# A change to a kernel

A Trainium2 kernel in Tile for eight cores. Each change is traced through the code before it is run; then its result is given, and at the end why.

## The inputs

From the reference program:

~~~python
kernel_name = 'mk_seq_preln_d1_jaxref_r8_6ce528'
_drawn_inputs = setup_float32
def setup_float32(seed: int=0):
    np.random.seed(seed)
    _w = jnp.asarray
    def _L0_attn_setup():
        import jax, jax.numpy as jnp
        import numpy as np
        key = jax.random.key(0)
        ks = jax.random.split(key, 5)
        B, S, D = (1, 512, 256)
        H, Dh = (16, 128)
        scale = 1.0 / np.sqrt(D).astype(np.float32)
        return {'x': jax.random.normal(ks[0], (B, S, D), dtype=jnp.float32), 'W_K': jax.random.normal(ks[1], (H, Dh, D), dtype=jnp.float32) * scale, 'W_Q': jax.random.normal(ks[2], (H, Dh, D), dtype=jnp.float32) * scale, 'W_V': jax.random.normal(ks[3], (H, Dh, D), dtype=jnp.float32) * scale, 'W_O': jax.random.normal(ks[4], (D, H * Dh), dtype=jnp.float32) * scale}
    _L0_attn_in = _L0_attn_setup()
    def _L0_ffn_setup():
        import jax, jax.numpy as jnp
        import numpy as np
        EPS = 1e-08
        def _quantize(w):
            gamma = jnp.mean(jnp.abs(w))
            return jnp.clip(jnp.round(w / (gamma + EPS)), -1.0, 1.0)
        def _bitlinear(x, w):
            return jnp.matmul(x, _quantize(w).T)
        key = jax.random.key(0)
        k1, k2, k3, k4 = jax.random.split(key, 4)
        d, h = (256, 704)
        x = jax.random.normal(k1, (4, 256, d), dtype=jnp.float32)
        w1 = jax.random.normal(k2, (h, d), dtype=jnp.float32)
        w2 = jax.random.normal(k3, (h, d), dtype=jnp.float32)
        w3 = jax.random.normal(k4, (d, h), dtype=jnp.float32)
        return {'x': x, 'w1': w1, 'w2': w2, 'w3': w3}
    _L0_ffn_in = _L0_ffn_setup()
    _d = {'L0_attn_x': _L0_attn_in['x'], 'L0_attn_W_K': _L0_attn_in['W_K'], 'L0_attn_W_Q': _L0_attn_in['W_Q'], 'L0_attn_W_V': _L0_attn_in['W_V'], 'L0_attn_W_O': _L0_attn_in['W_O'], 'L0_ffn_w1': _L0_ffn_in['w1'], 'L0_ffn_w2': _L0_ffn_in['w2'], 'L0_ffn_w3': _L0_ffn_in['w3']}
    _x0 = _d['L0_attn_x']
    _d['L0_attn_x'] = jax.random.normal(jax.random.fold_in(jax.random.key(0), 1), (4, 1024, 256), dtype=_x0.dtype)
    del _x0
    return _d
def setup_float32(seed=0):
    import zlib
    import numpy as np
    out = dict(_drawn_inputs(seed))
    spreads = {}
    factors = {}
    for name, (base, spread) in spreads.items():
        noise = np.random.default_rng([zlib.crc32(name.encode()), seed]).standard_normal(out[name].shape)
        drawn = base * np.exp(spread * noise) if base else spread * noise
        out[name] = jnp.asarray(drawn.astype(out[name].dtype))
    for name, factor in factors.items():
        out[name] = (out[name] * factor).astype(out[name].dtype)
    return out
def setup_inputs():
    return {k: jnp.asarray(v).astype(jnp.bfloat16) for k, v in setup_float32(0).items()}
~~~

## The kernel

This version passes the check below.

~~~python
from concourse import mybir
import concourse.bass as bass
from concourse.libnrt import (
    PhysicalAddress,
    get_dma_mask_from_physical,
    logical_to_physical_core_id,
)
BF = mybir.dt.bfloat16
F32 = mybir.dt.float32
ACTF = mybir.ActivationFunctionType
OP = mybir.AluOpType
AX = mybir.AxisListType
POOL = mybir.EngineType.Pool
GROUP = [list(range(8))]
def input_shard_spec():
    return {
        "L0_attn_x": (("core_a", "core_b"), None, None),
        "L0_attn_W_K": ("hbm", None, None),
        "L0_attn_W_Q": ("hbm", None, None),
        "L0_attn_W_V": ("hbm", None, None),
        "L0_attn_W_O": (None, "hbm"),
    }
def route(arm, rank):
    logical = arm.logical - arm.logical % 8 + rank
    phys = logical_to_physical_core_id(logical, arm.node_id_4, trn_type="TRN2")
    pa = PhysicalAddress.from_phys(phys, node_id=arm.node_id_4)
    return pa.pnc, pa.rid, get_dma_mask_from_physical(arm.pa.phys, phys)
def bits(mask, n=16):
    out = 0
    for e in range(16):
        if mask >> e & 1 and n:
            out |= 1 << e
            n -= 1
    return out
def popcount(mask):
    return bin(mask).count("1")
def kernel(tc, ins, outs):
    nc = tc.nc
    x, wk, wq, wv, wo = (ins["L0_attn_" + k] for k in ("x", "W_K", "W_Q", "W_V", "W_O"))
    w1, w2, w3 = (ins["L0_ffn_" + k] for k in ("w1", "w2", "w3"))
    out = outs[0]
    H = 8
    HID = 704
    KO = [0, 128, 256, 384, 512, 576]
    with (
        tc.sbuf_pool(name="const", bufs=1) as cp,
        tc.sbuf_pool(name="work", bufs=2) as wp,
        tc.sbuf_pool(name="probs", bufs=12) as pp,
        tc.psum_pool(name="ps_s", bufs=2) as ps_s,
        tc.psum_pool(name="ps_z", bufs=2) as ps_z,
        tc.psum_pool(name="ps_m", bufs=2) as ps_m,
    ):
        xs = cp.tile([128, 8, 256], BF, name="xs")
        xv = x[0].rearrange("(t p) d -> p t d", p=128)
        for i in range(4):
            nc.scalar.dma_start(out=xs[:, 2 * i : 2 * i + 2, :], in_=xv[:, 2 * i : 2 * i + 2, :])
        wqT = cp.tile([128, 2, H * 128], BF, name="wqT")
        wkT = cp.tile([128, 2, H * 128], BF, name="wkT")
        wvT = cp.tile([128, 2, H * 128], BF, name="wvT")
        woT = cp.tile([128, H, 256], BF, name="woT")
        w1T = cp.tile([128, 2, HID], BF, name="w1T")
        w2T = cp.tile([128, 2, HID], BF, name="w2T")
        w3T = cp.tile([128, 6, 256], BF, name="w3T")
        for src, dst in ((wq, wqT), (wk, wkT), (wv, wvT)):
            flat = src.rearrange("h p d -> (h p) d")
            for c in range(2):
                nc.sync.dma_start(out=dst[:, c, :], in_=flat[:, c * 128 : c * 128 + 128], transpose=True)
        for h in range(H):
            nc.sync.dma_start(out=woT[:, h, :], in_=wo[:, h * 128 : h * 128 + 128], transpose=True)
        for src, dst in ((w1, w1T), (w2, w2T)):
            for c in range(2):
                nc.sync.dma_start(out=dst[:, c, :], in_=src[:, c * 128 : c * 128 + 128], transpose=True)
        for k in range(6):
            nc.sync.dma_start(out=w3T[:, k, :], in_=w3[:, KO[k] : KO[k] + 128], transpose=True)
        nc.gpsimd.memset(w3T[0:64, 5, :], 0.0)
        par_s = nc.sync.partition_id() % 2
        par_pe = nc.tensor.partition_id() % 2
        xm = cp.tile([128, 4, 256], BF, name="xm")
        xmv = x[0].rearrange("(c h p) d -> h p c d", h=2, p=128)
        nc.sync.dma_start(
            out=xm[:], in_=xmv[bass.ds(par_s, 1), :, :, :].rearrange("o p c d -> (o p) c d")
        )
        ident = cp.tile([128, 128], BF, name="ident")
        nc.gpsimd.memset(ident[:], 1.0)
        nc.gpsimd.affine_select(
            out=ident[:], in_=ident[:], pattern=[[-1, 128]], compare_op=OP.is_equal,
            fill=0.0, base=0, channel_multiplier=1,
        )
        ones_f = cp.tile([128, 128], F32, name="ones_f")
        nc.vector.memset(ones_f[:], 1.0)
        mhalf = cp.tile([128, 4], F32, name="mhalf")
        nc.vector.memset(mhalf[:], -0.5)
        qk = cp.tile([128, H, 2, 1024], BF, name="qk")
        V = cp.tile([128, 8, H, 130], BF, name="V")
        nc.gpsimd.memset(V[:, :, :, 128:130], 1.0)
        xT = cp.tile([128, 2, 1024], BF, name="xT")
        gat = cp.tile([128, 4, 8, 256], BF, name="gat")
        nc.gpsimd.memset(gat[:], 0.0)
        recv = cp.tile([128, 4, 256], BF, name="recv")
        send = cp.tile([128, 4, 256], BF, name="send")
        def layernorm(src, dst, n):
            mv = wp.tile([128, n, 2], F32, name="mv", tag=f"mv{n}")
            for t in range(n):
                st = wp.tile([128, 6], F32, name="st", tag="st", bufs=4)
                nc.vector.bn_stats(st[:], src[:, t, :])
                nc.vector.bn_aggr(mv[:, t, :], st[:])
            rs = wp.tile([128, n], F32, name="rs", tag=f"rs{n}")
            ve = wp.tile([128, n], F32, name="ve", tag=f"ve{n}")
            nc.vector.tensor_scalar(out=ve[:], in0=mv[:, :, 1], scalar1=1e-5, scalar2=None, op0=OP.add)
            nc.gpsimd.tensor_tensor(out=rs[:], in0=ve[:], in1=mhalf[:, 0:n], op=OP.pow)
            for t in range(n):
                nc.vector.tensor_scalar(
                    out=dst[:, t, :], in0=src[:, t, :], scalar1=mv[:, t, 0:1],
                    scalar2=rs[:, t : t + 1], op0=OP.subtract, op1=OP.mult,
                )
        xh = cp.tile([128, 8, 256], BF, name="xh")
        def ln_tokens(i):
            layernorm(xs[:, 2 * i : 2 * i + 2, :], xh[:, 2 * i : 2 * i + 2, :], 2)
            pt = ps_m.tile([128, 2, 2, 128], BF, name="pt", tag="m")
            for t in range(2):
                for c in range(2):
                    nc.tensor.transpose(pt[:, c, t, :], xh[:, 2 * i + t, c * 128 : c * 128 + 128], ident[:])
            nc.vector.tensor_copy(
                xT[:, :, 256 * i : 256 * i + 256].rearrange("p c (t q) -> p c t q", t=2), pt[:]
            )
        evac_n = [0]
        def evac(o, i):
            evac_n[0] += 1
            if evac_n[0] % 2:
                nc.scalar.copy(o, i)
            else:
                nc.vector.tensor_copy(o, i)
        def proj(half, big):
            ts = slice(half * 512, half * 512 + 512)
            for h in range(H):
                hs = slice(h * 128, h * 128 + 128)
                if big:
                    p = ps_s.tile([128, 2, 512], F32, name="p", tag="s")
                    for w, wT in enumerate((wqT, wkT)):
                        for c in range(2):
                            nc.tensor.matmul(p[:, w, :], wT[:, c, hs], xT[:, c, ts], start=c == 0, stop=c == 1)
                    evac(qk[:, h, :, ts], p[:])
                else:
                    for w, wT in enumerate((wqT, wkT)):
                        p = ps_m.tile([128, 512], F32, name="pm", tag="m")
                        for c in range(2):
                            nc.tensor.matmul(p[:], wT[:, c, hs], xT[:, c, ts], start=c == 0, stop=c == 1)
                        evac(qk[:, h, w, ts], p[:])
            for t in range(half * 4, half * 4 + 4):
                if big:
                    p = ps_s.tile([128, 2, 512], F32, name="p", tag="s")
                for g in range(2):
                    gs = slice(g * 512, g * 512 + 512)
                    o = p[:, g, :] if big else ps_m.tile([128, 512], F32, name="pm", tag="m")[:]
                    for c in range(2):
                        nc.tensor.matmul(o, xT[:, c, t * 128 : t * 128 + 128], wvT[:, c, gs], start=c == 0, stop=c == 1)
                    if not big:
                        evac(V[:, t, g * 4 : g * 4 + 4, 0:128], o.rearrange("p (h e) -> p h e", h=4))
                if big:
                    evac(V[:, t, :, 0:128], p[:].rearrange("p g (h e) -> p (g h) e", h=4))
        SC = 1.0 / float(128.0) ** 0.5
        def attention(c, zT):
            q0 = c * 256
            for hp in range(H // 2):
                zn = wp.tile([128, 2, 2, 128], BF, name="zn", tag="zn", bufs=3)
                for hh in range(2):
                    h = hp * 2 + hh
                    pieces = [(j, q0, 256) for j in range(2 * c + 1)] + [(2 * c + 1, q0 + 128, 128)]
                    where = {}
                    for g0 in range(0, len(pieces), 4):
                        grp = pieces[g0 : g0 + 4]
                        w = sum(p[2] for p in grp)
                        s = ps_s.tile([128, 1024], F32, name="s", tag="s")
                        e = pp.tile([128, 1024], BF, name="e", tag="e")
                        off = 0
                        for j, qs, n in grp:
                            nc.tensor.matmul(
                                s[:, off : off + n], qk[:, h, 1, j * 128 : j * 128 + 128],
                                qk[:, h, 0, qs : qs + n], start=True, stop=True,
                            )
                            where[j] = (e, off, qs)
                            off += n
                        nc.scalar.activation(e[:, 0:w], s[:, 0:w], ACTF.Exp, scale=SC)
                        for j, qs, n in grp:
                            if j >= 2 * c:
                                o = where[j][1]
                                nc.gpsimd.affine_select(
                                    out=e[:, o : o + 128], in_=e[:, o : o + 128], pattern=[[1, 128]],
                                    compare_op=OP.is_ge, fill=0.0, base=0, channel_multiplier=-1,
                                )
                    z = ps_z.tile([128, 2, 130], F32, name="z", tag="z")
                    for t in range(2):
                        n = 2 * c + t + 1
                        for j in range(n):
                            e, off, qs = where[j]
                            o = off + q0 + t * 128 - qs
                            nc.tensor.matmul(
                                z[:, t, 0:129], e[:, o : o + 128], V[:, j, h, 0:129],
                                start=j == 0, stop=j == n - 1,
                            )
                    rz = wp.tile([128, 2, 1], F32, name="rz", tag="rz", bufs=4)
                    nc.vector.reciprocal(rz[:], z[:, :, 128:129])
                    nc.vector.tensor_tensor(
                        out=zn[:, hh, :, :], in0=z[:, :, 0:128],
                        in1=rz[:].to_broadcast([128, 2, 128]), op=OP.mult,
                    )
                pt = ps_m.tile([128, 2, 2, 128], BF, name="pt", tag="m")
                for hh in range(2):
                    for t in range(2):
                        nc.tensor.transpose(pt[:, hh, t, :], zn[:, hh, t, :], ident[:])
                nc.vector.tensor_copy(
                    zT[:, 2 * hp : 2 * hp + 2, :], pt[:].rearrange("p a t q -> p a (t q)")
                )
        def project_out(c, zT):
            p = ps_m.tile([128, 2, 256], F32, name="po", tag="m")
            for s in (1, 0):
                off = par_pe * 128 if s == 0 else (1 - par_pe) * 128
                for h in range(H):
                    nc.tensor.matmul(
                        p[:, s, :], zT[:, h, bass.ds(off, 128)], woT[:, h, :],
                        start=h == 0, stop=h == H - 1,
                    )
            nc.vector.tensor_copy(send[:, c, :], p[:, 1, :])
            a = wp.tile([128, 256], F32, name="a", tag="a", bufs=4)
            nc.vector.tensor_tensor(out=a[:], in0=p[:, 0, :], in1=xm[:, c, :], op=OP.add)
            return a
        def quantize():
            sums = cp.tile([128, 3], F32, name="sums")
            junk = cp.tile([128, 6 * 256], BF, name="junk")
            views = [w1T[:].rearrange("p c n -> p (c n)"), w2T[:].rearrange("p c n -> p (c n)"), w3T[:].rearrange("p c n -> p (c n)")]
            for i, v in enumerate(views):
                n = v.shape[1]
                nc.scalar.activation(junk[:, 0:n], v, ACTF.Abs, accum_out=sums[:, i : i + 1])
            tot = ps_m.tile([128, 3], F32, name="tot", tag="m")
            nc.tensor.matmul(tot[:], ones_f[:], sums[:], start=True, stop=True)
            th = cp.tile([128, 2, 3], F32, name="th")
            for i, sgn in enumerate((0.5, -0.5)):
                nc.vector.tensor_scalar(
                    out=th[:, i, :], in0=tot[:], scalar1=sgn / (HID * 256.0), scalar2=sgn * 1e-8,
                    op0=OP.mult, op1=OP.add,
                )
            for i, v in enumerate(views):
                n = v.shape[1]
                lo = cp.tile([128, 6 * 256], BF, name=f"lo{i}")
                nc.vector.tensor_scalar(out=lo[:, 0:n], in0=v, scalar1=th[:, 1, i : i + 1], scalar2=None, op0=OP.is_lt)
                nc.vector.scalar_tensor_tensor(
                    out=v, in0=v, scalar=th[:, 0, i : i + 1], in1=lo[:, 0:n], op0=OP.is_gt, op1=OP.subtract
                )
        def ffn(c, a):
            x1 = wp.tile([128, 256], F32, name="x1", tag="x1")
            nc.vector.tensor_tensor(out=x1[:], in0=a[:], in1=recv[:, c, :], op=OP.add)
            xn = wp.tile([128, 256], BF, name="xn", tag="xn")
            layernorm(x1[:].unsqueeze(1), xn[:].unsqueeze(1), 1)
            pt = ps_m.tile([128, 2, 128], BF, name="pt2", tag="m")
            for d in range(2):
                nc.tensor.transpose(pt[:, d, :], xn[:, d * 128 : d * 128 + 128], ident[:])
            xnT = wp.tile([128, 2, 128], BF, name="xnT", tag="xnT")
            nc.vector.tensor_copy(xnT[:], pt[:])
            hid = wp.tile([128, 6, 128], BF, name="hid", tag="hid")
            hp1 = ps_s.tile([128, 8, 128], F32, name="hp1", tag="s")
            hp2 = ps_s.tile([128, 8, 128], F32, name="hp2", tag="s")
            for dst, wT in ((hp1, w1T), (hp2, w2T)):
                for k in range(6):
                    for d in range(2):
                        nc.tensor.matmul(
                            dst[:, k, :], wT[:, d, KO[k] : KO[k] + 128], xnT[:, d, :],
                            start=d == 0, stop=d == 1,
                        )
            sg = wp.tile([128, 6, 128], BF, name="sg", tag="sg")
            nc.scalar.activation(sg[:], hp1[:, 0:6, :], ACTF.Tanh, scale=0.5)
            nc.vector.scalar_tensor_tensor(
                out=hid[:], in0=sg[:], scalar=1.0, in1=hp2[:, 0:6, :], op0=OP.add, op1=OP.mult
            )
            y = ps_m.tile([128, 256], F32, name="y", tag="m")
            for k in range(6):
                nc.tensor.matmul(y[:], hid[:, k, :], w3T[:, k, :], start=k == 0, stop=k == 5)
            nc.vector.scalar_tensor_tensor(
                out=gat[:, c, 0, :], in0=y[:], scalar=0.5, in1=x1[:], op0=OP.mult, op1=OP.add
            )
        ov = out.rearrange("b (c h p) d -> c h p b d", h=2, p=128)
        for i in range(4):
            ln_tokens(i)
        proj(0, True)
        zTs = [cp.tile([128, H, 256], BF, name=f"zT{c}") for c in range(4)]
        attention(0, zTs[0])
        quantize()
        attention(1, zTs[1])
        proj(1, False)
        with tc.collective(
            replica_groups=GROUP, shared_outs=[recv[:], gat[:]], sems=8
        ) as cc:
            xsem, gsem = cc.sems[0:4], cc.sems[4:8]
            def exchange(c):
                for arm in tc.SwitchCoreId([POOL]):
                    pid, rid, mask = route(arm, (arm.logical % 8) ^ 1)
                    cc.remote_dma(
                        recv[:, c, :], send[:, c, :], remote_sem=xsem[c],
                        pid=pid, routing_id=rid, dma_engine_mask=bits(mask),
                    )
                    cc.wait_inc(xsem[c], popcount(bits(mask)), acquire=[recv[:]])
            def gather(c):
                for arm in tc.SwitchCoreId([POOL]):
                    me = arm.logical % 8
                    if me:
                        pid, rid, mask = route(arm, 0)
                        cc.remote_dma(
                            gat[:, c, me, :], gat[:, c, 0, :], remote_sem=gsem[c],
                            pid=pid, routing_id=rid, dma_engine_mask=bits(mask),
                        )
                    else:
                        n = 0
                        for r in range(1, 8):
                            logical = arm.logical - arm.logical % 8
                            src = logical_to_physical_core_id(logical + r, arm.node_id_4, trn_type="TRN2")
                            n += popcount(bits(get_dma_mask_from_physical(src, arm.pa.phys)))
                        cc.wait_inc(gsem[c], n, acquire=[gat[:]])
                gv = gat[:, c, :, :].rearrange("p (b h) d -> h p b d", h=2)
                for h in range(2):
                    nc.sync.dma_start(out=ov[c, h], in_=gv[h])
            for c in range(4):
                if c >= 2:
                    attention(c, zTs[c])
                a = project_out(c, zTs[c])
                exchange(c)
                ffn(c, a)
                gather(c)
~~~

## The check

Each version is built for the chip and then run in the instruction-level simulator with its race detector on. The run must end, and the outputs must be finite and agree with the reference within bounds. A version can fail by a data race, a semaphore race, a deadlock, NaN or inf, wrong values, a read of memory that it has not written, or a refusal by the build. The simulator fills memory that was never written with NaN and refuses most reads of bytes that still belong to an earlier tile. Tile gives a tile its slot at its first write; tiles of one tag take their slots in the order in which the code first writes them, while other ready work may be reordered; a deadlock over slots is found when the kernel is built.

## Change 1, to the kernel above

~~~diff
--- before.py
+++ after.py
@@ -62,17 +62,12 @@
         w2T = cp.tile([128, 2, HID], BF, name="w2T")
         w3T = cp.tile([128, 6, 256], BF, name="w3T")
         for src, dst in ((wq, wqT), (wk, wkT), (wv, wvT)):
-            flat = src.rearrange("h p d -> (h p) d")
-            for c in range(2):
-                nc.sync.dma_start(out=dst[:, c, :], in_=flat[:, c * 128 : c * 128 + 128], transpose=True)
-        for h in range(H):
-            nc.sync.dma_start(out=woT[:, h, :], in_=wo[:, h * 128 : h * 128 + 128], transpose=True)
-        for src, dst in ((w1, w1T), (w2, w2T)):
-            for c in range(2):
-                nc.sync.dma_start(out=dst[:, c, :], in_=src[:, c * 128 : c * 128 + 128], transpose=True)
-        for k in range(6):
-            nc.sync.dma_start(out=w3T[:, k, :], in_=w3[:, KO[k] : KO[k] + 128], transpose=True)
-        nc.gpsimd.memset(w3T[0:64, 5, :], 0.0)
+            nc.sync.dma_start(out=dst[:], in_=src.rearrange("h p d -> (h p) d"), transpose=True)
+        nc.sync.dma_start(out=woT[:], in_=wo[:, :], transpose=True)
+        nc.sync.dma_start(out=w1T[:], in_=w1[:, :], transpose=True)
+        nc.sync.dma_start(out=w2T[:], in_=w2[:, :], transpose=True)
+        nc.sync.dma_start(out=w3T[:, 0:5, :], in_=w3[:, 0:640], transpose=True)
+        nc.sync.dma_start(out=w3T[:, 5, :], in_=w3[:, 576:704], transpose=True)
         par_s = nc.sync.partition_id() % 2
         par_pe = nc.tensor.partition_id() % 2
         xm = cp.tile([128, 4, 256], BF, name="xm")
@@ -88,6 +83,8 @@
         )
         ones_f = cp.tile([128, 128], F32, name="ones_f")
         nc.vector.memset(ones_f[:], 1.0)
+        epsc = cp.tile([128, 1], F32, name="epsc")
+        nc.vector.memset(epsc[:], 1e-5)
         mhalf = cp.tile([128, 4], F32, name="mhalf")
         nc.vector.memset(mhalf[:], -0.5)
         qk = cp.tile([128, H, 2, 1024], BF, name="qk")
@@ -95,27 +92,36 @@
         nc.gpsimd.memset(V[:, :, :, 128:130], 1.0)
         xT = cp.tile([128, 2, 1024], BF, name="xT")
         gat = cp.tile([128, 4, 8, 256], BF, name="gat")
-        nc.gpsimd.memset(gat[:], 0.0)
+        nc.gpsimd.memset(gat[:, :, 1:8, :].bitcast(F32), 0.0)
         recv = cp.tile([128, 4, 256], BF, name="recv")
         send = cp.tile([128, 4, 256], BF, name="send")
-        def layernorm(src, dst, n):
-            mv = wp.tile([128, n, 2], F32, name="mv", tag=f"mv{n}")
-            for t in range(n):
-                st = wp.tile([128, 6], F32, name="st", tag="st", bufs=4)
-                nc.vector.bn_stats(st[:], src[:, t, :])
-                nc.vector.bn_aggr(mv[:, t, :], st[:])
-            rs = wp.tile([128, n], F32, name="rs", tag=f"rs{n}")
-            ve = wp.tile([128, n], F32, name="ve", tag=f"ve{n}")
-            nc.vector.tensor_scalar(out=ve[:], in0=mv[:, :, 1], scalar1=1e-5, scalar2=None, op0=OP.add)
-            nc.gpsimd.tensor_tensor(out=rs[:], in0=ve[:], in1=mhalf[:, 0:n], op=OP.pow)
-            for t in range(n):
-                nc.vector.tensor_scalar(
-                    out=dst[:, t, :], in0=src[:, t, :], scalar1=mv[:, t, 0:1],
-                    scalar2=rs[:, t : t + 1], op0=OP.subtract, op1=OP.mult,
-                )
+        def stats(src, dst):
+            st = wp.tile([128, 6], F32, name="st", tag="st", bufs=8)
+            nc.vector.bn_stats(st[:], src)
+            nc.vector.bn_aggr(dst, st[:])
+        def normalize(dst, src, mv, rs):
+            nc.vector.tensor_scalar(
+                out=dst, in0=src, scalar1=mv[:, 0:1], scalar2=rs, op0=OP.subtract, op1=OP.mult
+            )
         xh = cp.tile([128, 8, 256], BF, name="xh")
+        mv1 = cp.tile([128, 8, 2], F32, name="mv1")
+        sd1 = cp.tile([128, 8], F32, name="sd1")
+        rs1 = cp.tile([128, 8], F32, name="rs1")
+        nb1 = cp.tile([128, 8], F32, name="nb1")
         def ln_tokens(i):
-            layernorm(xs[:, 2 * i : 2 * i + 2, :], xh[:, 2 * i : 2 * i + 2, :], 2)
+            sl = slice(2 * i, 2 * i + 2)
+            for t in (2 * i, 2 * i + 1):
+                stats(xs[:, t, :], mv1[:, t, :])
+            nc.scalar.activation(sd1[:, sl], mv1[:, sl, 1], ACTF.Sqrt, bias=epsc[:])
+            nc.vector.reciprocal(rs1[:, sl], sd1[:, sl])
+            nc.vector.scalar_tensor_tensor(
+                out=nb1[:, sl], in0=mv1[:, sl, 0], scalar=-1.0, in1=rs1[:, sl], op0=OP.mult, op1=OP.mult
+            )
+            normalize(xh[:, 2 * i, :], xs[:, 2 * i, :], mv1[:, 2 * i, :], rs1[:, 2 * i : 2 * i + 1])
+            t = 2 * i + 1
+            nc.scalar.activation(
+                xh[:, t, :], xs[:, t, :], ACTF.Identity, scale=rs1[:, t : t + 1], bias=nb1[:, t : t + 1]
+            )
             pt = ps_m.tile([128, 2, 2, 128], BF, name="pt", tag="m")
             for t in range(2):
                 for c in range(2):
@@ -130,9 +136,9 @@
                 nc.scalar.copy(o, i)
             else:
                 nc.vector.tensor_copy(o, i)
-        def proj(half, big):
+        def proj(half, big, heads=range(H), tiles=range(4)):
             ts = slice(half * 512, half * 512 + 512)
-            for h in range(H):
+            for h in heads:
                 hs = slice(h * 128, h * 128 + 128)
                 if big:
                     p = ps_s.tile([128, 2, 512], F32, name="p", tag="s")
@@ -146,7 +152,7 @@
                         for c in range(2):
                             nc.tensor.matmul(p[:], wT[:, c, hs], xT[:, c, ts], start=c == 0, stop=c == 1)
                         evac(qk[:, h, w, ts], p[:])
-            for t in range(half * 4, half * 4 + 4):
+            for t in (half * 4 + t for t in tiles):
                 if big:
                     p = ps_s.tile([128, 2, 512], F32, name="p", tag="s")
                 for g in range(2):
@@ -159,9 +165,9 @@
                 if big:
                     evac(V[:, t, :, 0:128], p[:].rearrange("p g (h e) -> p (g h) e", h=4))
         SC = 1.0 / float(128.0) ** 0.5
-        def attention(c, zT):
+        def attention(c, zT, hp):
             q0 = c * 256
-            for hp in range(H // 2):
+            if True:
                 zn = wp.tile([128, 2, 2, 128], BF, name="zn", tag="zn", bufs=3)
                 for hh in range(2):
                     h = hp * 2 + hh
@@ -225,14 +231,16 @@
             nc.vector.tensor_tensor(out=a[:], in0=p[:, 0, :], in1=xm[:, c, :], op=OP.add)
             return a
         def quantize():
-            sums = cp.tile([128, 3], F32, name="sums")
+            sums = cp.tile([128, 4], F32, name="sums")
+            nc.vector.memset(sums[:], 0.0)
             junk = cp.tile([128, 6 * 256], BF, name="junk")
             views = [w1T[:].rearrange("p c n -> p (c n)"), w2T[:].rearrange("p c n -> p (c n)"), w3T[:].rearrange("p c n -> p (c n)")]
-            for i, v in enumerate(views):
-                n = v.shape[1]
-                nc.scalar.activation(junk[:, 0:n], v, ACTF.Abs, accum_out=sums[:, i : i + 1])
+            for i, v in enumerate((views[0], views[1], views[2][:, 0:1280], views[2][64:128, 1280:1536])):
+                p, n = v.shape
+                nc.scalar.activation(junk[128 - p : 128, 0:n], v, ACTF.Abs, accum_out=sums[128 - p : 128, i : i + 1])
+            nc.vector.tensor_tensor(out=sums[:, 2:3], in0=sums[:, 2:3], in1=sums[:, 3:4], op=OP.add)
             tot = ps_m.tile([128, 3], F32, name="tot", tag="m")
-            nc.tensor.matmul(tot[:], ones_f[:], sums[:], start=True, stop=True)
+            nc.tensor.matmul(tot[:], ones_f[:], sums[:, 0:3], start=True, stop=True)
             th = cp.tile([128, 2, 3], F32, name="th")
             for i, sgn in enumerate((0.5, -0.5)):
                 nc.vector.tensor_scalar(
@@ -250,7 +258,13 @@
             x1 = wp.tile([128, 256], F32, name="x1", tag="x1")
             nc.vector.tensor_tensor(out=x1[:], in0=a[:], in1=recv[:, c, :], op=OP.add)
             xn = wp.tile([128, 256], BF, name="xn", tag="xn")
-            layernorm(x1[:].unsqueeze(1), xn[:].unsqueeze(1), 1)
+            mv = wp.tile([128, 2], F32, name="mv", tag="mv")
+            rs = wp.tile([128, 1], F32, name="rs", tag="rs")
+            stats(x1[:], mv[:])
+            nc.gpsimd.scalar_tensor_tensor(
+                out=rs[:], in0=mv[:, 1:2], scalar=1e-5, in1=mhalf[:, 0:1], op0=OP.add, op1=OP.pow
+            )
+            normalize(xn[:], x1[:], mv, rs[:])
             pt = ps_m.tile([128, 2, 128], BF, name="pt2", tag="m")
             for d in range(2):
                 nc.tensor.transpose(pt[:, d, :], xn[:, d * 128 : d * 128 + 128], ident[:])
@@ -273,7 +287,8 @@
             )
             y = ps_m.tile([128, 256], F32, name="y", tag="m")
             for k in range(6):
-                nc.tensor.matmul(y[:], hid[:, k, :], w3T[:, k, :], start=k == 0, stop=k == 5)
+                lo = 64 if k == 5 else 0
+                nc.tensor.matmul(y[:], hid[lo:128, k, :], w3T[lo:128, k, :], start=k == 0, stop=k == 5)
             nc.vector.scalar_tensor_tensor(
                 out=gat[:, c, 0, :], in0=y[:], scalar=0.5, in1=x1[:], op0=OP.mult, op1=OP.add
             )
@@ -282,45 +297,66 @@
             ln_tokens(i)
         proj(0, True)
         zTs = [cp.tile([128, H, 256], BF, name=f"zT{c}") for c in range(4)]
-        attention(0, zTs[0])
+        for hp in range(4):
+            attention(0, zTs[0], hp)
+            attention(1, zTs[1], hp)
+            proj(1, False, (2 * hp, 2 * hp + 1), (hp,))
         quantize()
-        attention(1, zTs[1])
-        proj(1, False)
         with tc.collective(
             replica_groups=GROUP, shared_outs=[recv[:], gat[:]], sems=8
         ) as cc:
             xsem, gsem = cc.sems[0:4], cc.sems[4:8]
-            def exchange(c):
-                for arm in tc.SwitchCoreId([POOL]):
-                    pid, rid, mask = route(arm, (arm.logical % 8) ^ 1)
+            def send_exchange(c, arm):
+                pid, rid, mask = route(arm, (arm.logical % 8) ^ 1)
+                cc.remote_dma(
+                    recv[:, c, :], send[:, c, :], remote_sem=xsem[c],
+                    pid=pid, routing_id=rid, dma_engine_mask=bits(mask),
+                )
+                cc.wait_inc(xsem[c], popcount(bits(mask)), acquire=[recv[:, c, :]])
+            def send_gather(c, arm):
+                me = arm.logical % 8
+                if me:
+                    pid, rid, mask = route(arm, 0)
                     cc.remote_dma(
-                        recv[:, c, :], send[:, c, :], remote_sem=xsem[c],
+                        gat[:, c, me, :], gat[:, c, 0, :], remote_sem=gsem[c],
                         pid=pid, routing_id=rid, dma_engine_mask=bits(mask),
                     )
-                    cc.wait_inc(xsem[c], popcount(bits(mask)), acquire=[recv[:]])
-            def gather(c):
+                else:
+                    n = 0
+                    for r in range(1, 8):
+                        logical = arm.logical - arm.logical % 8
+                        src = logical_to_physical_core_id(logical + r, arm.node_id_4, trn_type="TRN2")
+                        n += popcount(bits(get_dma_mask_from_physical(src, arm.pa.phys)))
+                    cc.wait_inc(gsem[c], n, acquire=[gat[:, c, :, :]])
+            def talk(xc, gc):
                 for arm in tc.SwitchCoreId([POOL]):
-                    me = arm.logical % 8
-                    if me:
-                        pid, rid, mask = route(arm, 0)
-                        cc.remote_dma(
-                            gat[:, c, me, :], gat[:, c, 0, :], remote_sem=gsem[c],
-                            pid=pid, routing_id=rid, dma_engine_mask=bits(mask),
-                        )
-                    else:
-                        n = 0
-                        for r in range(1, 8):
-                            logical = arm.logical - arm.logical % 8
-                            src = logical_to_physical_core_id(logical + r, arm.node_id_4, trn_type="TRN2")
-                            n += popcount(bits(get_dma_mask_from_physical(src, arm.pa.phys)))
-                        cc.wait_inc(gsem[c], n, acquire=[gat[:]])
-                gv = gat[:, c, :, :].rearrange("p (b h) d -> h p b d", h=2)
-                for h in range(2):
-                    nc.sync.dma_start(out=ov[c, h], in_=gv[h])
-            for c in range(4):
-                if c >= 2:
-                    attention(c, zTs[c])
-                a = project_out(c, zTs[c])
-                exchange(c)
-                ffn(c, a)
-                gather(c)
+                    if xc is not None:
+                        send_exchange(xc, arm)
+                    if gc is not None:
+                        send_gather(gc, arm)
+                if gc is not None:
+                    gv = gat[:, gc, :, :].rearrange("p (b h) d -> h p b d", h=2)
+                    nc.sync.dma_start(out=ov[gc, 0], in_=gv[0])
+                    nc.scalar.dma_start(out=ov[gc, 1], in_=gv[1])
+            a = [None] * 4
+            for c in (0, 1):
+                a[c] = project_out(c, zTs[c])
+            talk(0, None)
+            talk(1, None)
+            for hp in range(4):
+                attention(2, zTs[2], hp)
+                if hp == 1:
+                    ffn(0, a[0])
+                if hp == 3:
+                    ffn(1, a[1])
+            a[2] = project_out(2, zTs[2])
+            talk(2, 0)
+            for hp in range(4):
+                attention(3, zTs[3], hp)
+                if hp == 1:
+                    talk(None, 1)
+                    ffn(2, a[2])
+            a[3] = project_out(3, zTs[3])
+            talk(3, 2)
+            ffn(3, a[3])
+            talk(None, 3)
~~~

### Trace

1. Hunks in order.
- Weight loads: one transposing DMA per matrix into `wqT`, `wkT`, `wvT`, `woT`, `w1T`, `w2T`; two for `w3T`; the memset of `w3T[0:64, 5, :]` goes.
- `epsc` is new, [128, 1] F32.
- The `gat` memset covers slots 1 to 7 through an F32 bitcast.
- `layernorm` becomes `stats`/`normalize`; `mv1`, `sd1`, `rs1`, `nb1` are new; tag `st` has 8 buffers.
- `ln_tokens` uses ACT Sqrt and Identity.
- `proj` takes `heads` and `tiles`; `attention` takes `hp`.
- `quantize` gets a fourth `sums` column.
- `ffn` uses tags `mv` and `rs`, a Pool `scalar_tensor_tensor`, and a 64-row last matmul.
- The driver interleaves work; `talk` merges exchange and gather, narrows `acquire`, and stores half of the output from ACT.

2. Do the wide transposes place the same bytes? `src.rearrange("h p d -> (h p) d")` is [1024, 256]; its transpose is 256 rows of 1024, and `dst[:]` is [128, 2, 1024]. With the 256 rows taken as chunk then partition, row c*128+p lands at `dst[p, c, :]`, as in the old loop. `wo` is [256, 1024] to [128, 8, 256]; `w1` is [704, 256] to [128, 2, 704]; `w3[:, 0:640]` to [128, 5, 256]. Source row counts 1024, 256 and 704 are multiples of 16, dtype is two bytes, the destination is SBUF and the queue is SP, as the Trainium skill's DMA page asks. The printed lines do not show how the builder orders the chunks in a 3-D destination; that stays a residual risk. All these transposes are on one queue, so no second transposing stream arises.

3. Who covers the removed memset? Slot 5 holds columns 576..703, so partitions 0..63 duplicate 576..639, already in slot 4 partitions 64..127. The users of slot 5 are `quantize` and the last FFN matmul. The matmul uses `lo = 64`, hence hidden units 640..703 from `hid[64:128, 5, :]`, where `KO[5] = 576` gives row 64 = unit 640. Slots 0..4 give 0..639. Each unit counts once.

4. Is the 64-row matmul legal? Both operands start at partition 64 with 64 rows; output is [128, 256] F32, 1 KiB in one bank. The PSUM page warns of different row tiles of one tiling mode writing a bank together. Here k=4 uses all four row groups and k=5 uses groups 2 and 3, a subset, so it is not the case of two disjoint row tiles running side by side; matmuls also start and complete in program order. The next `y` is a new tile. `start` is only at k=0 and covers the same columns and quadrants, so k=5 adds.

5. `quantize` sums. `sums` is [128, 4] and zeroed on DVE before ACT writes. Trip 0: p=128, n=1408, column 0. Trip 2: n=1280, column 2. Trip 3: p=64, n=256, `junk[64:128, 0:256]`, `sums[64:128, 3:4]`. Rows 0..63 of column 3 hold zero. Column 2 plus column 3 then counts 704*256 elements of w3, matching `HID * 256.0`. The matmul reads columns 0..2. Later ternarisation covers slot 5 rows 0..63 too, which are written by the transpose and unused after.

6. First norm. For i=0, `stats` writes `mv1[:, 0, :]` and `mv1[:, 1, :]`; Sqrt reads the variance with `bias=epsc[:]`, memset earlier; reciprocal gives rs; `nb1` = -mean*rs. Token tile 0 uses (x-mean)*rs on DVE; tile 1 uses rs*x+nb on ACT, the same value. i=3 touches columns 6 and 7. Scale and bias are [128, 1] F32 in SBUF, legal. The table load for Sqrt versus Exp is placed by the compiler, as the ScalarE page says.

7. Pool `scalar_tensor_tensor`: (var + 1e-5) pow -0.5, all operands in SBUF, F32, [128, 1]. `mhalf[:, 0:1]` is written. No PSUM operand appears. The Trainium skill does not say whether this opcode has a Pool form; the `pow` operator itself runs on Pool in the old code. This leaves a small build risk.

8. Is `gat` wholly defined? Slot 0 of every c is written by `ffn(c)` into `gat[:, c, 0, :]` before `talk` with gc=c. Slots 1..7 are zeroed: 256 BF elements become 128 F32 words, zero bits alike. The store reads all eight slots after that, so no NaN is read.

9. Loop coverage. `proj(0, True)` uses default heads 0..7 and tiles 0..3. Then hp=0: heads 0, 1 and tile 4; hp=1: heads 2, 3 and tile 5; hp=3: heads 6, 7 and tile 7. Attention 0 and 1 read tokens below 512 only (c=1: j=0..3, q from 256 to 511). Attention 2 and 3 come after all of it. All four hp of each `zTs[c]` precede `project_out(c)`: 0 and 1 in the first loop, 2 and 3 in their own.

10. Slots. Four `a` tiles with `bufs=4`: no wait. `e`: two per head at c=3, 12 buffers. `s`: attention takes one at a time; `ffn` takes two, and these wait only for earlier exp or evacuation. `m` tiles (`pt`, `pm`, `tot`, `po`, `pt2`, `y`) are each consumed before a third is needed, in code order. SBUF growth is under 1 KiB.

11. Could `talk` deadlock? Every core runs x0, x1, (x2, g0), g1, (x3, g2), g3 on Pool. In `talk(2, 0)` core 0 sends x2, waits for core 1's x2, then waits for gsem[0]. Core 1 sends x2, waits for core 0's x2 (already sent), then sends g0. Cores 2..7 pair likewise. Core 0 in g1 waits for senders that depend only on their own pair. In `talk(3, 2)` core 1 waits on core 0's x3, which follows core 0's g0 and g1 waits, both fed by core 1 before. No cycle.

12. Does the ACT store add one? `nc.scalar.dma_start(out=ov[gc, 1], ...)` waits on core 0 for gather gc; attention 3's exps may sit behind it on ACT. The gather of 0 needs only other cores' `ffn(0)` and x2, sent earlier. It ends.

13. Narrowed acquires: `ffn(c)` reads `recv[:, c, :]`, acquired for the same c in `talk`: 0 and 1 before attention 2; 2 in `talk(2, 0)` before `ffn(2)`; 3 before `ffn(3)`. The store reads `gat[:, gc]`, acquired as `gat[:, c, :, :]`. Each xsem and gsem index is waited on once, with its own increments, so no foreign increment can meet a wait.

14. Gathers follow their data: `ffn(0)` and `ffn(1)` sit in attention 2's loop, before `talk(2, 0)` and `talk(None, 1)`; `ffn(2)` precedes `talk(3, 2)`; `ffn(3)` precedes the last. `send[:, c, :]` and each recv and gat slice are written once, so no remote write meets an older reader.

15. Weighing: no fault follows from the printed lines. The riskiest new access is the ffn read of a separately acquired `recv[:, c, :]`, closed by `acquire=[recv[:, c, :]]` with xsem[c]. Residual doubt lies in the 3-D transposing DMA, the Pool opcode and the 64-row matmul. The forecast is a pass.

Verdict before the run: it passes the check (chance of passing: 80 in 100).

### Result

The version was refused by the build.

~~~text
ValueError: I-2981: Engine Pool is invalid for TensorScalarPtr instruction. Must be DVE. A scalar_tensor_tensor runs only on the Vector engine (DVE), and the compiler refuses the program. Use nc.vector.scalar_tensor_tensor
~~~

## Trying a fix

Step 7 named this build risk: `nc.gpsimd.scalar_tensor_tensor` in `ffn` is the only such call on Pool, and I-2981 demands DVE. The repair puts the add of 1e-5 on DVE and leaves `pow` in the Pool `tensor_tensor` form that the passing kernel used.

~~~diff
--- before.py
+++ after.py
@@ -262,7 +262,7 @@
             rs = wp.tile([128, 1], F32, name="rs", tag="rs")
             stats(x1[:], mv[:])
-            nc.gpsimd.scalar_tensor_tensor(
-                out=rs[:], in0=mv[:, 1:2], scalar=1e-5, in1=mhalf[:, 0:1], op0=OP.add, op1=OP.pow
-            )
+            ve = wp.tile([128, 1], F32, name="ve", tag="ve")
+            nc.vector.tensor_scalar(out=ve[:], in0=mv[:, 1:2], scalar1=1e-5, scalar2=None, op0=OP.add)
+            nc.gpsimd.tensor_tensor(out=rs[:], in0=ve[:], in1=mhalf[:, 0:1], op=OP.pow)
             normalize(xn[:], x1[:], mv, rs[:])
             pt = ps_m.tile([128, 2, 128], BF, name="pt2", tag="m")
~~~

Both replacement instructions had these engines and operators in the passing kernel, so the refusal should go. Tag `ve` adds two small buffers; each tile is written by DVE and read once by Pool, so no slot cycle arises. The refusal came before the simulator ran, so the wide transposes, the 64-row matmul and the merged `talk` remain unproved. A pass is more likely than not. Chance of passing: 74 in 100.

The patched version passed the check.

The run confirms that the build accepts the split pair and that the rest of change 1 passes with it, though no run tested the wide transposes, the 64-row matmul or the merged `talk` alone; the patched version was not run on a chip. The patch removes the refused Pool call and adds no extra order. It gives up only the fused form of the add and the power. No other printed place needs the same mend.

## Why change 1 failed

The deciding rule comes from the build's message: a `scalar_tensor_tensor` runs only on the Vector engine. The rule names the engine, so the F32 operands in SBUF could not make the Pool call legal. Before change 1, `layernorm` put the add on DVE and gave Pool only a `tensor_tensor` with `op=OP.pow`, and the other `scalar_tensor_tensor` calls were all on `nc.vector`.

On a chip. The build refuses this version, so no program exists and nothing reaches a chip.

The trace in hindsight. Step 7 stood on the faulty line and let it go as a small build risk. It checked memory, dtype and PSUM, and then leaned on "the `pow` operator itself runs on Pool in the old code". That operator ran there inside a `tensor_tensor`, which says nothing of the fused opcode. The contrast in the first kernel pointed at the risk without stating the rule. Step 15 kept the opcode as a residual doubt yet named the `recv` read as the riskiest access.

Step 11's waits are misdescribed: `wait_inc` executes nothing by default, so Pool does not stop at each one; later uses of the acquired buffers wait, as the store of step 12 does. No cycle follows either way. Step 14's claim that each gat slice is "written once" overlooks the memset of slots 1 to 7, which the gather writes again on core 0; the patched version keeps both writes.

To carry over. When a change issues an opcode on an engine that did not run it before, whether by fusing instructions or by moving one, check that the opcode itself is allowed there; a passing `tensor_tensor` with the same operator does not show that `scalar_tensor_tensor` is.
